# A change to a kernel

A Trainium2 kernel in raw Bass. Each change is traced through the code before it is run; then its result is given, and at the end why.

## The inputs

From the reference program:

~~~python
kernel_name = 'mk_xattn_ffn_d2_seqx_r4_407cd9'
~~~

The reference program's inputs, by name, type and shape:

~~~text
x: float32 [2, 1024, 256]
ctx_1024: float32 [2, 77, 256]
L0_xattn_w_q: float32 [256, 256]
L0_xattn_w_kv: float32 [256, 32]
L0_xattn_w_concat: float32 [256, 256]
L0_ffn_router_w: float32 [8, 256]
L0_ffn_gate_w: float32 [8, 1024, 256]
L0_ffn_up_w: float32 [8, 1024, 256]
L0_ffn_down_w: float32 [8, 256, 1024]
L1_xattn_Wq: float32 [256, 256]
L1_xattn_bq: float32 [256]
L1_xattn_Wk: float32 [256, 256]
L1_xattn_bk: float32 [256]
L1_xattn_Wv: float32 [256, 256]
L1_xattn_bv: float32 [256]
L1_ffn_gate_w: float32 [8, 256]
L1_ffn_w1: float32 [8, 256, 256]
L1_ffn_w2: float32 [8, 256, 256]
L1_ffn_w3: float32 [8, 256, 256]
L1_ffn_w1s: float32 [1, 256, 256]
L1_ffn_w2s: float32 [1, 256, 256]
L1_ffn_w3s: float32 [1, 256, 256]
~~~

## The kernel

This version passes the check below. Parts that the changes do not touch are left out, as marked.

~~~python
import numpy as np
import concourse.bass as bass
from concourse import mybir
from contextlib import ExitStack
P = 128
D = 256
KC = D // P
BATCH, SEQ, NKEY = 2, 1024, 77
NT = BATCH * SEQ // P
GT = 4
NG = NT // GT
GW = GT * P
HEADS, DH = 16, 16
# ... lines 14 to 17 left out
UW = HU * NKEY
KD = 72
NW = -(-UW // P)
# ... lines 21 to 30 left out
E = 8
# ... lines 32 to 35 left out
SPAN = (2, 2, 1, 2, 2, 1, 2, 1) * 3
T0 = len(SPAN)
PAIRS, SINGLES = SPAN.count(2), SPAN.count(1)
BLOCKS = 2 * PAIRS + SINGLES
assert BLOCKS == (NT * P * 2 + E * (P - 1)) // P and SINGLES > E
SLOT = [SPAN[:t].count(2) if SPAN[t] == 2 else PAIRS + SPAN[:t].count(1) for t in range(T0)]
COL = [2 * s if s < PAIRS else PAIRS + s for s in SLOT]
COLS = BLOCKS + BLOCKS % 2
RING = 4
XRING = 8
TL = 4
AHEAD = 8
TOP = 2
# ... lines 49 to 52 left out
NB0 = 6
# ... lines 54 to 68 left out
def build_program(nc, A):
# ... lines 70 to 73 left out
    with ctx:
        sem = lambda name: ctx.enter_context(nc.semaphore(name))
# ... lines 76 to 88 left out
        lane1 = sb("lane1", [P, 1])
# ... lines 90 to 95 left out
        ones = sb("ones", [P, P])
# ... lines 97 to 123 left out
        def norm_set(n, x, t_hi, t_lo):
            d = {k: sb(f"{k}_{n}", shape) for k, shape in (("st", [P, GT, 6]), ("mv", [P, GT, 2]), ("rs", [P, 2, GT]))}
            d.update(x=x, t_hi=t_hi, t_lo=t_lo)
            d.update({k: sem(f"n{n}_{k}") for k in ("var", "rstd", "xn", "mm", "hi", "lo")})
# ... lines 128 to 133 left out
        nb = norm_set("b", xnb[:, 0:GT, :], None, None)
# ... lines 135 to 141 left out
        top = sb("top", [P, 2, NT])
        oh = sb("oh", [P, 2, NT, E])
        msk = sb("msk", [P, NT + 1, E], bf16)
        tmp3 = sb("tmp3", [P, NT, E])
        picked = sb("picked", [P, 2, NT, E])
        n_e = sb("n_e", [P, E])
# ... lines 148 to 165 left out
        eid = [sb(f"eid{n}", [1, T0], i32) for n in range(2)]
# ... lines 167 to 170 left out
        wsum = sb("wsum", [P, E])
# ... lines 172 to 205 left out
        oh_a = sb("oh_a", [P, 2, NT // TL, COLS, TL], bf16, rt)
        oha = sb("oha", [P, 2, 2, NT // TL, COLS, TL], bf16, rt)
# ... lines 208 to 232 left out
        def shared_part(h, g):
            at = slice(0, 2) if g == NG - 1 else slice(2, 4)
# ... lines 235 to 247 left out
        def landed_late(g, c):
            if g < 2:
                return xnb[:, (TOP * g + c) * GT:(TOP * g + c + 1) * GT, :]
            return wr[:, TOP * (g - 2) + c, :].rearrange("p (t d) -> p t d", d=D)
        ps = ctx.enter_context(nc.psum_tensor("ps", [P, 8, 512], f32))
        x_first, x_in, c_in, w_in0, wc_in, l1_in, ws_in = sem("x_first"), sem("x_in"), sem("c_in"), sem("w_in0"), sem("wc_in"), sem("l1_in"), sem("ws_in")
# ... lines 254 to 263 left out
        cc_mm, x1_ok, xn_st, ht_mm = (sem(n) for n in ("cc_mm", "x1_ok", "xn_st", "ht_mm"))
        lg_mm, lg_ok = sem("lg_mm"), sem("lg_ok")
# ... lines 266 to 272 stand in the diff
        lt_mm, lt_cp, st_mm, x2d_ok = sem("lt_mm"), sem("lt_cp"), sem("st_mm"), sem("x2d_ok")
        yl_in, x2_ok, x5_ok = [sem(f"yl_in{b}") for b in range(NG)], sem("x2_ok"), sem("x5_ok")
        l_max, l_exp, p1_mm, p1_ok, o1_mm, x3_ok, t1_ok, x3n_ok = (sem(n) for n in (
            "l_max", "l_exp", "p1_mm", "p1_ok", "o1_mm", "x3_ok", "t1_ok", "x3n_ok"))
        sgu_mm, ss_ok, shf_ok, sh_hi, sh_lo, sd_mm, so_ok, so_st = (sem(n) for n in (
            "sgu_mm", "ss_ok", "shf_ok", "sh_hi", "sh_lo", "sd_mm", "so_ok", "so_st"))
        def ffn_sems(n):
            d = {k: sem(f"f{n}_{k}") for k in ("w_hi", "w_lo", "xt_mm", "xt_hi", "xt_lo", "gu_mm",
                                               "silu", "h_mul", "h_hi", "h_lo", "d_mm", "y_ok")}
            if n == 0:
                d.update({k: [sem(f"f{n}_{k}{p}") for p in range(2)] for k in ("x_in", "y_st")})
            return d
        f0, f1 = ffn_sems(0), ffn_sems(1)
        x1_in, y1_st = [sem(f"x1_in{k}") for k in range(XRING)], [sem(f"y1_st{k}") for k in range(RING)]
        w_in = [sem(f"w_in_{b}") for b in range(NB0)]
# ... lines 288 to 292 left out
        def mm(out, w, x, start, stop):
            return nc.tensor.matmul(out, w, x, start=start, stop=stop, skip_group_check=True)
# ... lines 295 to 305 left out
            return last
        def chosen(r, k):
# ... lines 308 to 314 stand in the diff
            return 3 * (g % 2)
        def slot_of(u):
# ... lines 317 to 373 left out
        def bank_free(engine, kind, n):
            k = turns.index((kind, n)) - len(POOLED)
            if k >= 0:
                engine.wait_ge({"x": na["lo"], "q": q_ls, "m": mx_ok, "t": mt_ok, "d": rb_ok, "c": x1_ok,
# ... lines 378 to 398 left out
        def moved(t):
            return 16 * sum(SPAN[k] for k in range(t % 2, t + 1, 2))
# ... lines 401 to 403 left out
        def _(sp):
            def load_x(g):
                sp.dma_start(x_all[:, g * GT:(g + 1) * GT, :], A["x"][:, g * GT:(g + 1) * GT, :]
                             ).then_inc(x_in if g else x_first, 16)
            sp.dma_start(ctxT[:, :, :], A["ctxT"]).then_inc(c_in, 16)
            sp.dma_start(wkv[:, :, :], A["wkv"]).then_inc(c_in, 16)
            load_x(0)
            sp.dma_start(wraw[:, :, :], A["wq"]).then_inc(w_in0, 16)
            for g in range(1, NG):
                load_x(g)
            sp.dma_start(wraw2[:, :, :], A["wc"]).then_inc(wc_in, 16)
            sp.dma_start(rw[:, :, :, :], A["rw"]).then_inc(wc_in, 16)
            for dst, name in ((w1k, "w1k"), (w1qT, "w1qT"), (w1v, "w1v")):
                sp.dma_start(dst[:, :, :], A[name]).then_inc(l1_in, 16)
            sp.dma_start(bk[:, :], A["bk"]).then_inc(l1_in, 16)
            sp.dma_start(bq[:, :], A["bq"]).then_inc(l1_in, 16)
            sp.dma_start(bv[:, :], A["bv"]).then_inc(l1_in, 16)
            sp.wait_ge(ident_ok, 1)
            sp.dma_start(y0_d[0:TOP * NT * P, :].rearrange("(a p) d -> p a d", p=P),
                         zrow[:, :].rearrange("p (o d) -> p o d", o=1).to_broadcast([P, TOP * NT, D])).then_inc(l1_in, 16)
            with sp.Fori(0, NG) as g:
                sp.wait_ge(nb["xn"], g + 1)
                sp.dma_start(rows(xn_d, g), nb["x"][:, :, :]).then_inc(xn_st, 16)
                sp.dma_start(rows(xn_d, g + NG), nb["x"][:, :, :]).then_inc(xn_st, 16)
            sp.wait_ge(r0["eid"], 1)
            def load0(t, b, e):
                if t:
                    sp.wait_ge(f0["w_lo"], parted(t - 1, b))
# ... lines 432 to 437 stand in the diff
            def load_y(y_d, g, landing):
                for c in range(TOP):
                    sp.dma_start(landing(g, c), rows(y_d, c * NG + g)).then_inc(yl_in[g], 16)
            for t in (T0 - 2, T0 - 3):
                sp.wait_ge(f0["y_st"][t % 2], moved(t))
            sp.wait_ge(f0["w_lo"], parted(T0 - 1, G0 - 1))
            for g in range(2):
                load_y(y0_d, g, landed_last)
            sp.wait_ge(f0["w_lo"], parted(T0 - 1, NB0 - 1))
            sp.wait_ge(f0["xt_mm"], T0)
            for g in range(2, NG):
                load_y(y0_d, g, landed_last)
# ... lines 450 to 457 stand in the diff
                    sp.dma_start(wr[:, 2 * (t % 2) + b, 0:n], A[name][ds(e * P, P), :]).then_inc(w_in[2 * (t % 2) + b], 16)
            def store_scaled(g, c):
                last = g == NG - 1
                sp.wait_ge(x3n_ok if last else xs_ok, 2 + c if last else TOP * g + c + 1)
                sp.dma_start(rows(xm_d, c * NG + g), xnb[:, g * GT:(g + 1) * GT, :] if c else once[g][:, :, :]).then_inc(xn_st, 16)
            store_scaled(0, 0)
            store_scaled(0, 1)
# ... lines 465 to 475 stand in the diff
            for t in range(T0 - RING, T0):
                sp.wait_ge(y1_st[t % RING], ring_sum(t, RING))
            for g in range(NG):
                load_y(y1_d, g, landed_late)
            for g in range(NG):
                sp.wait_ge(x5_ok, g + 1)
                sp.dma_start(rows(out_d, g), group(x_all, g)).then_inc(so_st, 16)
            for s, v in ((so_st, 16 * NG), (xn_st, 64 * NG)):
                sp.wait_ge(s, v)
        @block.gpsimd
        def _(pool):
            g = nc.gpsimd
            ch = Count(pool_ch)
            def link(ins):
                ins.then_inc(ch.sem, 1)
                pool.wait_ge(ch.sem, ch.up())
# ... lines 492 to 497 left out
            link(g.memset(ones[:, :], 1.0))
# ... lines 499 to 549 left out
            g.iota(pad1[:, :], pattern=[[P, COLS]], base=TOP * NT * P + 1, channel_multiplier=1, **io).then_inc(const_ok, 1)
# ... lines 551 to 590 left out
            def gather(t, src, f, col, n, span):
                for half in range(span):
                    alone(pool)
                    pool.indirect_dma_start(xr[:, t % 2, half, :], None, src,
                                            bass.IndirectOffsetOnAxis(ap=gat[n][:, col + half:col + half + 1], axis=0)
                                            ).then_inc(f["x_in"][t % 2], 16)
# ... lines 597 to 601 left out
            pool.wait_ge(r0["tab"], 1)
# ... lines 603 to 605 left out
            pool.wait_ge(r0["tab"], 2)
            for t in range(T0):
                if t + 2 < T0:
                    pool.wait_ge(f0["xt_mm"], t + 1)
                    pool.wait_ge(f0["x_in"][t % 2], moved(t))
# ... lines 611 to 614 left out
                if t >= 2:
                    pool.wait_ge(f0["y_st"][t % 2], moved(t - 2))
# ... lines 617 to 632 left out
            def last_rows():
                q, mv, rs = NG - 1, mv1["b"], rs1["b"]
                pool.wait_ge(nb["rstd"], 2 * NG)
# ... lines 636 to 640 left out
                pool.wait_ge(r1["top"], at(r1, "top") + 2)
                for c in range(TOP):
                    if c:
                        pool.wait_ge(nb["mm"], KC * NG)
# ... lines 645 to 663 left out
            pool.wait_ge(r1["tab"], at(r1, "tab") + 1)
# ... lines 665 to 681 left out
            pool.wait_ge(r1["tab"], at(r1, "tab") + 2)
# ... lines 683 to 687 left out
        def _(act):
# ... lines 689 to 691 left out
            def split_hi(n, k, b0, to=None):
                for c in range(KC):
                    act.wait_ge(n["mm"], KC * k + c + 1)
                    copy((to or n)["t_hi"][:, c, :], ps[:, b0 + c, :]).then_inc(n["hi"], 1)
# ... lines 696 to 702 left out
            def rows_hi(g):
                if g >= 1:
                    act.wait_ge(q_mm, KC * g)
                for c in range(KC):
                    act.wait_ge(na["mm"], KC * g + c + 1)
                    copy(na["t_hi"][:, c, :], ps[:, bank_of("x", KC * g + c + 1), :]).then_inc(na["hi"], 1)
# ... lines 709 to 739 left out
            def exponents(r, k):
                act.wait_ge(r["sub"], at(r, "sub") + k + 1)
                ts = chosen(r, k)
                s.activation(ex[:, ts, :], pr[:, ts, :], ACT.Exp).then_inc(r["exp"], 1)
# ... lines 744 to 753 left out
            for b in range(SG * (NG + 2)):
# ... lines 755 to 781 left out
                if b < NBLK:
# ... lines 783 to 789 left out
                    s.activation(p_hi[0:w, b % 4, :], ps[0:w, b % 2, :], ACT.Exp, scale=DH ** -0.5).then_inc(p_ex, 1)
# ... lines 791 to 807 left out
            for j in range(GT):
                t = (NG - 1) * GT + j
                ins = s.activation(nb["x"][:, j, :], x_all[:, t, :], ACT.Identity, bias=nm1[:, 0, j:j + 1],
                                   scale=nb["rs"][:, (NG - 1) % 2, j:j + 1])
            ins.then_inc(nb["xn"], 1)
# ... lines 813 to 821 left out
            def y0(t):
                if t >= 2:
                    act.wait_ge(f0["y_st"][t % 2], moved(t - 2))
                if t == 0:
                    act.wait_ge(mw_ok, 1)
                for half in range(SPAN[t]):
                    act.wait_ge(f0["d_mm"], halves(t, half))
                    s.activation(ye[:, t % 2, half, :], ps[:, 4 + half, 0:D], ACT.Copy,
                                 scale=mw_t[:, SLOT[t]:SLOT[t] + 1]).then_inc(f0["y_ok"], 1)
# ... lines 831 to 874 left out
                    w0_hi(t + 1, 1)
# ... lines 876 to 881 stand in the diff
            for t in range(T0):
                (single0, pair0)[SPAN[t] - 1](t)
            def last_hi(t):
                act.wait_ge(f0["y_st"][t % 2], moved(t - 2))
                act.wait_ge(f0["d_mm"], halves(t, 0))
                mean = mw_t[:, SLOT[t]:SLOT[t] + 1]
                s.activation(ye[:, t % 2, 0, :], ps[:, 4, 0:D], ACT.Copy, scale=mean)
                s.activation(y_hi, ps[:, 4, 0:D], ACT.Copy, scale=mean).then_inc(f0["y_ok"], 1)
# ... lines 890 to 922 left out
            def normed_rows(g):
                act.wait_ge(nm_ok, g + 1)
                for j in range(GT):
                    ins = s.activation(xnb[:, g * GT + j, :], x_all[:, g * GT + j, :], ACT.Identity, bias=nm1[:, g, j:j + 1],
                                       scale=rs1["b"][:, g, j:j + 1])
                ins.then_inc(nb["xn"], 1)
            def normed_turned(g):
                if g >= 2:
                    act.wait_ge(lt_mm, NG + g + 1)
                for c in range(KC):
                    act.wait_ge(nb["mm"], KC * g + c + 1)
                    copy((tb_hi[:, g - 2, c, :] if g >= 2 else tn32[:, g, c, :]), ps[:, banks_turned(g) + c, :]).then_inc(nb["hi"], 1)
# ... lines 935 to 939 left out
            def gate_shared(g, i):
                act.wait_ge(sgu_mm, KC * g + i + 1)
                if g:
                    act.wait_ge(shf_ok, KC * (g - 1) + i + 1)
                s.activation(sgs[:, i, :], ps[:, bank_shared(g, i, 0), :], ACT.Silu).then_inc(ss_ok, 1)
            def shared_hi(g):
                for i in range(KC):
                    act.wait_ge(shf_ok, KC * g + i + 1)
# ... lines 948 to 952 left out
            def scaled(g, c):
                act.wait_ge(r1["top"], at(r1, "top") + g // 2 + 1)
                if c:
                    act.wait_ge(nb["mm"], KC * (g + 1))
                else:
                    act.wait_ge(nb["xn"], NG + g + 1)
                for j in range(GT):
                    t = g * GT + j
                    ins = s.activation(xnb[:, t, :] if c else once[g][:, j, :], xnb[:, t, :], ACT.Copy, scale=top[:, c, t:t + 1])
                ins.then_inc(xs_ok, 1)
# ... lines 963 to 982 left out
            exponents(r1, 0)
# ... lines 984 to 986 left out
            copy_logits1(3)
# ... lines 988 to 1006 stand in the diff
                copy(xe_hi[:, t % 2, :, 0:n], ps[:, 6 + t % 2, 0:KC * n].rearrange("p (c n) -> p c n", c=KC)
                     ).then_inc(f1["xt_hi"], 1)
# ... lines 1009 to 1013 left out
            def tile1(t):
# ... lines 1015 to 1017 left out
                if t == 0:
                    x1_hi(1)
                elif t + 2 < T0:
                    x1_hi(t + 2)
# ... lines 1022 to 1027 left out
                if t + 2 < T0:
                    w1_hi(t + 2, 0)
                if t:
                    y1(t - 1)
                if t + 1 < T0:
                    w1_hi(t + 1, 1)
                if t == 0:
                    x1_hi(2)
                    shared_hi(1)
# ... lines 1037 to 1044 stand in the diff
            for g in (2, 3):
                for i in range(KC):
                    gate_shared(g, i)
                shared_hi(g)
        @block.vector
        def _(dve):
            v = nc.vector
            ch = Count(dve_ch)
            def link(ins):
                ins.then_inc(ch.sem, 1)
                dve.wait_ge(ch.sem, ch.up())
            def sub(o, a, b):
# ... lines 1057 to 1072 left out
            def split_lo(n, k, b0, to=None):
                d = to or n
                for c in range(KC):
                    dve.wait_ge(n["hi"], KC * k + c + 1)
                    sub(d["t_lo"][:, c, :], ps[:, b0 + c, :], d["t_hi"][:, c, :]).then_inc(n["lo"], 1)
# ... lines 1078 to 1096 left out
            sub(wq_lo[:, :, :], wraw[:, :, :], wq_hi[:, :, :]).then_inc(ws0_lo, 1)
            def block_values(b):
                dve.wait_ge(const_ok, 3)
                dve.wait_ge(kv_mm, b + 2)
                for j in range(NW):
                    at, w = (b * NW + j) * DH, min(P, UW - P * j)
# ... lines 1103 to 1106 left out
            def block_lo(b):
                dve.wait_ge(kv_hi, b + 2)
                sub(v_lo[:, b, :, :], vraw[:, b, :, :], v_hi[:, b, :, :]).then_inc(kv_lo, 1)
            def rows_lo(g):
                for c in range(KC):
                    dve.wait_ge(na["hi"], KC * g + c + 1)
                    sub(na["t_lo"][:, c, :], ps[:, bank_of("x", KC * g + c + 1), :], na["t_hi"][:, c, :]
                        ).then_inc(na["lo"], 1)
# ... lines 1115 to 1150 left out
            def exceed(r, k):
                ts = chosen(r, k)
                link(v.tensor_reduce(mx[:, ts], lg[:, ts, :], AX.X, ALU.max))
                sub(pr[:, ts, :], lg[:, ts, :], b_tile(mx[:, ts])).then_inc(r["sub"], 1)
            def choose_first(r, k):
                ts = chosen(r, k)
                dve.wait_ge(r["sub"], at(r, "sub") + k + 1)
# ... lines 1158 to 1160 left out
            def choose_second(r, k):
                ts = chosen(r, k)
                dve.wait_ge(r["exp"], at(r, "exp") + k + 1)
# ... lines 1164 to 1169 left out
                v.tensor_tensor(msk[:, ts, :], oh[:, 0, ts, :], oh[:, 1, ts, :], ALU.add).then_inc(r["msk"], 1)
            def scores_of(r, k):
# ... lines 1172 to 1174 left out
                v.tensor_tensor(top[:, 1, ts], top[:, 1, ts], top[:, 0, ts], ALU.mult).then_inc(r["top"], 1)
# ... lines 1176 to 1180 left out
            def keep_logits(g):
                dve.wait_ge(lg_mm, g + 1)
                dve.wait_ge(nb["rstd"], g + 1)
                v.tensor_tensor(lg[:, g * GT:(g + 1) * GT, :],
                                ps[:, bank_of("l", g + 1), 0:P].rearrange("p (t e) -> p t e", t=GT)[:, :, 0:E],
                                b_tile(nb["rs"][:, g % 2, :]), ALU.mult).then_inc(lg_ok, 1)
# ... lines 1187 to 1199 left out
            dve.wait_ge(x_in, 16 * (NG - 1))
# ... lines 1201 to 1215 left out
            for b in range(SG * (NG + 2)):
# ... lines 1217 to 1275 left out
                if b == 7:
                    dve.wait_ge(ws0_hi, 2)
                    sub(wc_lo[:, :, :], wraw2[:, :, :], wc_hi[:, :, :]).then_inc(ws0_lo, 1)
# ... lines 1279 to 1293 left out
            def place(n, r):
                counted = ps[:, (0, 6)[n], 0:(NT + 1) * E].rearrange("p (t e) -> p t e", e=E)
                dve.wait_ge(r["mm"], at(r, "mm") + 1)
# ... lines 1297 to 1308 left out
                v.tensor_scalar(eid[n][:, :], eid_f[0:1, :], -float(E - 1), None, ALU.add).then_inc(r["eid"], 1)
                v.tensor_scalar(from_e[:, :], cum_b[:, 0, :], float(FT), None, ALU.mult)
                link(sub(d_e[:, :], cum_b[:, 0, :], n_b[:, 0, :]))
                link(sub(move_e[:, :], n_b[:, 1, :], cum_b[:, 1, :]))
# ... lines 1313 to 1327 left out
                    return a.rearrange("p (h o t) -> p h o t", o=1, t=TL).to_broadcast([P, NT // TL, n, TL])
                def places(n):
# ... lines 1330 to 1338 stand in the diff
                found = ps[:, (2, 6)[n], 256:256 + 2 * COLS].rearrange("p (k q) -> p k q", k=2)
                dve.wait_ge(r["inv"], at(r, "inv") + 1)
                link(v.tensor_copy(fnd[:, :], found[:, 0, :]))
                link(v.scalar_tensor_tensor(fnd[:, :], found[:, 1, :], float(P), fnd[:, :], ALU.mult, ALU.add))
                v.tensor_scalar(gat[n][:, 0:COLS], fnd[:, :], -1.0, 0.0, ALU.add, ALU.max).then_inc(r["tab"], 1)
# ... lines 1344 to 1350 stand in the diff
                link(v.tensor_tensor(key[:, :, :], oh[:, 0, :, :], b_tile(wts[:, 0, :]), ALU.mult))
                link(v.tensor_tensor(tmp3[:, :, :], oh[:, 1, :, :], b_tile(wts[:, 1, :]), ALU.mult))
                link(v.tensor_tensor(key[:, :, :], key[:, :, :], tmp3[:, :, :], ALU.add))
                v.tensor_reduce(wsum[:, :], key[:, :, :].rearrange("p t e -> p e t"), AX.X, ALU.add).then_inc(ws_ok, 1)
            def mean_weights():
                dve.wait_ge(ws_mm, 1)
                link(v.tensor_scalar(d_e[:, :], n_e[:, :], 1.0, None, ALU.max))
                link(v.reciprocal(d_e[:, :], d_e[:, :]))
                link(v.tensor_tensor(mw_e[:, :], ps[:, 7, 0:E], d_e[:, :], ALU.mult))
                link(v.tensor_tensor(cmp_m[:, :, :], iota_m[:, :, :], b_tile(eid_f[:, :]), ALU.is_equal))
                link(v.tensor_tensor(cmp_m[:, :, :], cmp_m[:, :, :], b_row(mw_e[:, :], T0), ALU.mult))
                v.tensor_reduce(mw_t[:, :], cmp_m[:, :, :], AX.X, ALU.add).then_inc(mw_ok, 1)
            dve.wait_ge(lg_ok, NG)
            exceed(r0, 1)
            v.scalar_tensor_tensor(nm1[:, 0, :], nb["mv"][:, :, 0], -1.0, nb["rs"][:, (NG - 1) % 2, :], ALU.mult, ALU.mult
                                   ).then_inc(nm0_ok, 1)
            choose(r0, 1)
            place(0, r0)
            def w0_lo(t, b):
# ... lines 1370 to 1378 stand in the diff
                sub(xe_lo[:, t % 2, :, 0:n], ps[:, 6 + t % 2, 0:KC * n].rearrange("p (c n) -> p c n", c=KC),
                    xe_hi[:, t % 2, :, 0:n]).then_inc(f0["xt_lo"], 1)
            def turned_h_lo(t, k):
                dve.wait_ge(f0["h_hi"], parts_of(t, k))
                sub(h_lo[:, k, :, :].rearrange("p c n -> p (c n)"), ps[:, (5, 6 + t % 2)[k], :],
                    h_hi[:, k, :, :].rearrange("p c n -> p (c n)")).then_inc(f0["h_lo"], 1)
            def pair0(t):
                after = t > 0 and SPAN[t - 1] == 1
                for q in range(G0):
                    dve.wait_ge(f0["silu"], G0 * t + q + 1)
                    v.tensor_tensor(hf[:, q % 2, :], ps[:, 2 + q % 2, :], sg[:, q % 2, :], ALU.mult).then_inc(f0["h_mul"], 1)
                    if after and q == 0:
                        w0_lo(t, 2)
                    if after and q in (1, 2):
                        w0_lo(t, 3 + q)
                    if not after and q < 2:
                        w0_lo(t + 1, q)
                    if q == 2 and not after:
                        w0_lo(t + 1, 2)
                    if q == 3 and after:
                        w0_lo(t + 1, 2)
# ... lines 1400 to 1405 stand in the diff
                        w0_lo(t + 1, q - 1)
                w0_lo(t + 1, 3)
                x_lo0(t + 1)
                if SPAN[t + 1] == 2:
                    w0_lo(t + 1, 4)
                    w0_lo(t + 1, 5)
# ... lines 1412 to 1421 left out
            def single0(t):
                on = t + 1 < T0
                for q in range(G0):
# ... lines 1425 to 1427 left out
                    if q < 2:
                        w0_lo(t, 4 + q)
                    if q == 2:
                        turned_h_lo(t, 0)
                        if on:
                            w0_lo(t + 1, 0)
                if on:
                    x_lo0(t + 1)
                else:
                    places_last(0)
# ... lines 1438 to 1448 stand in the diff
                dve.wait_ge(yl_in[g], 32)
                x2g = x_all[:, g * GT:(g + 1) * GT, :]
                for c in range(TOP):
                    link(v.tensor_tensor(x2g, x2g, landed_last(g, c), ALU.add))
            def last_lo(t):
                dve.wait_ge(f0["y_ok"], halves(t, 0))
                sub(y_lo, ye[:, t % 2, 0, :], y_hi).then_inc(f0["h_lo"], 1)
# ... lines 1456 to 1478 left out
            def shift_of(g):
                dve.wait_ge(nb["rstd"], NG + g + 1)
# ... lines 1481 to 1502 left out
            def normed_lo(g):
                for c in range(KC):
                    dve.wait_ge(nb["hi"], KC * g + c + 1)
                    sub(tb_lo[g - 2][:, c, :], ps[:, banks_turned(g) + c, :], tb_hi[:, g - 2, c, :]).then_inc(nb["lo"], 1)
            def keep_logits1(g):
                dve.wait_ge(lg_mm, NG + g + 1)
                dve.wait_ge(nb["rstd"], NG + g + 1)
                v.tensor_tensor(group(lg, g), ps[:, 7, 0:P].rearrange("p (t e) -> p t e", t=GT)[:, :, 0:E],
                                b_tile(rs1["b"][:, g, :]), ALU.mult).then_inc(lg_ok, 1)
            def gated(g, parts=range(KC)):
                for i in parts:
                    dve.wait_ge(ss_ok, KC * g + i + 1)
                    if g >= 1:
                        dve.wait_ge(sh_lo, KC * (g - 1) + i + 1)
                    v.tensor_tensor(hfs[:, i, :], ps[:, bank_shared(g, i, 1), :], sgs[:, i, :], ALU.mult).then_inc(shf_ok, 1)
            def shared_lo(g):
                for i in range(KC):
                    dve.wait_ge(sh_hi, KC * g + i + 1)
                    sub(shared_part(h_lo, g)[:, i, :], hfs[:, i, :], shared_part(h_hi, g)[:, i, :]).then_inc(sh_lo, 1)
# ... lines 1522 to 1545 left out
            statistics1(nb, "b", 1)
# ... lines 1547 to 1550 left out
            exceed(r1, 0)
            statistics1(nb, "b", 2)
            shift_of(1)
            residual1(3)
            choose_first(r1, 0)
            keep_logits1(2)
            shift_of(2)
            statistics1(nb, "b", 3)
            choose_second(r1, 0)
            keep_logits1(3)
            dve.wait_ge(lg_ok, 2 * NG)
            exceed(r1, 1)
            scores_of(r1, 0)
            choose(r1, 1)
            place(1, r1)
            def w1_lo(t, b):
                p, n = t % 2, (WB, WB // 2)[b]
                dve.wait_ge((f1["w_hi"], wd_hi)[b], t + 1)
# ... lines 1569 to 1578 stand in the diff
                n = SPAN[t] * P
                dve.wait_ge(f1["xt_hi"], t + 1)
                sub(xe_lo[:, t % 2, :, 0:n], ps[:, 6 + t % 2, 0:KC * n].rearrange("p (c n) -> p c n", c=KC),
                    xe_hi[:, t % 2, :, 0:n]).then_inc(f1["xt_lo"], 1)
            def tile1(t):
# ... lines 1584 to 1590 left out
                elif t + 2 < T0:
                    x1_lo(t + 2)
                dve.wait_ge(f1["h_hi"], t + 1)
                if SPAN[t] == 2:
                    sub(h_lo[:, p, :, :].rearrange("p c n -> p (c n)"), hf[:, p, :],
                        h_hi[:, p, :, :].rearrange("p c n -> p (c n)")).then_inc(f1["h_lo"], 1)
                else:
                    sub(h_lo[:, p, :, 0:P], ps[:, 2 * p + 1, 0:2 * P].rearrange("p (c n) -> p c n", c=2),
# ... lines 1599 to 1606 left out
                    x1_lo(2)
                    shared_lo(1)
# ... lines 1609 to 1617 stand in the diff
            def add_last(g):
                dve.wait_ge(yl_in[g], 64)
# ... lines 1620 to 1622 left out
            gated(2)
            shared_lo(2)
            gated(3, (0,))
            add_last(0)
            gated(3, (1,))
# ... lines 1628 to 1635 left out
        def _(pe):
# ... lines 1637 to 1650 left out
            def block_rows(b):
                pe.wait_ge(ctx_ok, 1)
                for j in range(NW):
                    at, w = (b * NW + j) * DH, min(P, UW - P * j)
# ... lines 1655 to 1690 left out
            def queries(g, c):
                n = KC * g + c + 1
                pe.wait_ge(na["lo"], KC * (g + 1))
# ... lines 1694 to 1725 left out
            def idle_products0(k):
                for _ in range(k):
                    mm(ps[:, 4, :], na["t_hi"][:, 0, 0:P], na["t_hi"][:, 0, :], True, True)
# ... lines 1729 to 1742 left out
            def concat(g, half):
# ... lines 1744 to 1747 left out
                for j in range(2):
                    at = slice((2 * half + j) * P, (2 * half + j + 1) * P)
# ... lines 1750 to 1811 left out
            def count(r, b, part):
# ... lines 1813 to 1815 left out
                pe.wait_ge(r["msk"], at(r, "msk") + part + 1)
# ... lines 1817 to 1825 left out
            for b in range(SG * (NG + 2)):
# ... lines 1827 to 1888 left out
                if b == SG * (NG + 1) + 7:
# ... lines 1890 to 1896 stand in the diff
                ins.then_inc(r["inv"], 1)
            idle_products0(12)
# ... lines 1899 to 1905 stand in the diff
                for c in range(KC):
# ... lines 1907 to 1910 left out
            def gate_up(wb, bg, bu, p):
                for which, bk_ in ((0, bg), (1, bu)):
                    for j in range(2):
                        cols = [slice(c * 512 + which * 256 + j * P, c * 512 + which * 256 + (j + 1) * P) for c in range(KC)]
# ... lines 1915 to 1918 left out
            def down(k, half, wb, start, stop, row=None):
                q, j = k // 2 if row is None else row, k % 2
# ... lines 1921 to 1958 left out
            def pair0(t):
                for q in range(G0):
# ... lines 1961 to 1966 stand in the diff
                for part in (range(0, 6), range(6, 8)):
# ... lines 1968 to 1974 left out
            def single0(t):
# ... lines 1976 to 1980 left out
                    transpose0(t + 1)
# ... lines 1982 to 1989 stand in the diff
            pe.wait_ge(vg_hi, 1 + KC)
# ... lines 1991 to 2042 left out
            def turn_normed1(g):
                if g == NG - 1:
                    pe.wait_ge(x3n_ok, 1)
                else:
                    pe.wait_ge(nb["xn"], NG + g + 1)
                if g >= 2:
                    pe.wait_ge(nb["hi"], KC * (g - 1))
                else:
                    pe.wait_ge(x3_ok, GT * (NG + g - 1))
                for c in range(KC):
                    for j in range(GT):
                        ins = T.transpose(ps[:, banks_turned(g) + c, j * P:(j + 1) * P], xnb[:, g * GT + j, c * P:(c + 1) * P], ident[:, :])
# ... lines 2055 to 2071 stand in the diff
                            ins = mm(out, ws32[which][:, k, at], tn32[:, g, k, :], k == 0, k == KC - 1)
                    else:
                        ins = mm3(out, [(ws_hi[:, which, k, at], ws_lo[:, which, k, at], tb_hi[:, g - 2, k, :], tb_lo[g - 2][:, k, :])
                                        for k in range(KC)])
                    if which:
                        ins.then_inc(sgu_mm, 1)
# ... lines 2078 to 2085 stand in the diff
                        pe.wait_ge(f1["y_ok"], 1)
                elif g == 2:
# ... lines 2088 to 2124 left out
            turn_raw1(3)
            turn_normed1(1)
# ... lines 2127 to 2142 stand in the diff
                for c in range(KC):
                    for half in range(SPAN[t]):
                        ins = T.transpose(ps[:, 6 + t % 2, c * n + half * P:c * n + (half + 1) * P],
                                          x_ring(t, half)[:, c * P:(c + 1) * P], ident[:, :])
                ins.then_inc(f1["xt_mm"], 1)
            def gate_up1(t, then=None):
                p = t % 2
                pe.wait_ge(f1["xt_lo"], t + 1)
                pe.wait_ge(f1["w_lo"], t + 1)
                if t >= 2:
                    pe.wait_ge(f1["h_mul"], t - 1)
                if SPAN[t] == 2:
                    ins = gate_up(2 * p, 2 * p, 2 * p + 1, p)
                else:
                    cols = [slice(c * 2 * D, (c + 1) * 2 * D) for c in range(KC)]
                    ins = mm3x(ps[:, 2 * p, :], [(xe_hi[:, p, c, 0:P], xe_lo[:, p, c, 0:P],
                                                  w_hi[:, 2 * p, cols[c]], w_lo[:, 2 * p, cols[c]]) for c in range(KC)])
                ins.then_inc(f1["gu_mm"], 1)
                if (then or t + 2) < T0:
                    transpose1(then or t + 2)
# ... lines 2163 to 2168 left out
            def down1(t):
# ... lines 2170 to 2174 left out
                for half in range(SPAN[t]):
                    out, hs = ps[:, 4 + p, half * D:(half + 1) * D], slice(half * P, (half + 1) * P)
                    ins = mm3x(out, [(h_hi[:, p, j, hs], h_lo[:, p, j, hs],
                                      w_hi[:, 2 * p + 1, j * D:(j + 1) * D], w_lo[:, 2 * p + 1, j * D:(j + 1) * D])
# ... lines 2179 to 2190 stand in the diff
            transpose1(3)
            shared_down(1, 0)
            gate_up1(2)
# ... lines 2194 to 2197 left out
            gate_up1(3)
            pe.wait_ge(so_ok, 4)
            down1(2)
            for t in range(4, T0):
                gate_up1(t)
# ... lines 2203 to 2206 left out
            shared(2, 0)
            shared(2, 1)
            shared(3, 0)
            shared(3, 1)
# ... lines 2211 to 2256 left out
~~~

## The check

Each version is built for the chip and then run in the instruction-level simulator with its race detector on. The run must end, and the outputs must be finite and agree with the reference within bounds. A version can fail by a data race, a semaphore race, a deadlock, NaN or inf, wrong values, a read of memory that it has not written, or a refusal by the build. The simulator fills memory that was never written with NaN and refuses most reads of bytes that still belong to an earlier tile. The race detector takes semaphore waits and drains, with what follows from them, as order. Queue order serves between TensorE's matmuls and transposes, except in the row-tile case below; on another engine it does not order a compute instruction's write after an earlier compute instruction's read, whatever the distance. It also counts as data races, when nothing orders them, two engines on one PSUM bank and 32-partition quadrant, reads included; two matmuls from different row tiles of one tiling mode into one bank and quadrant; and two Pool instructions in which different Q7 cores both read or both write the same 16 partitions, the cores being counted from each operand's start partition. A wait on an engine's compute instruction covers its earlier compute instructions. Most reads of SBUF or PSUM bytes last written under another tensor's name are refused, padding included.

## Change 1, to the kernel above

~~~diff
--- before.py
+++ after.py
@@ -266,7 +266,7 @@
         rw_mm, rw_ok, nm0_ok, raw_mm, t32_ok = sem("rw_mm"), sem("rw_ok"), sem("nm0_ok"), sem("raw_mm"), sem("t32_ok")
         r0 = {k: sem(f"r_{k}") for k in ("sub", "exp", "msk", "mm", "hot", "inv", "eid", "tab", "top")}
         r1 = dict(r0)
-        FIRST_ROUTE = dict(sub=2, exp=2, msk=2, mm=1, hot=2, inv=1, eid=1, tab=2, top=0)
+        FIRST_ROUTE = dict(sub=2, exp=4, msk=2, mm=1, hot=3, inv=1, eid=1, tab=2, top=0)
         def at(r, k):
             return FIRST_ROUTE[k] if r is r1 else 0
         ws_ok, ws_mm, mw_ok = sem("ws_ok"), sem("ws_mm"), sem("mw_ok")
@@ -308,7 +308,7 @@
             cut = NT // 2 if r is r1 else NT - GT
             return (slice(0, cut), slice(cut, NT))[k]
         def bank_shared(g, i, which):
-            return (((2, 5), (7, 0)), ((3, 4), (2, 5)), ((0, 1), (2, 3)), ((0, 1), (2, 3)))[g][i][which]
+            return (((2, 5), (7, 2)), ((7, 5), (2, 7)), ((0, 1), (2, 3)), ((0, 1), (2, 3)))[g][i][which]
         def bank_down(g, h):
             return 5 - h if g == 1 else 6 + h if g == NG - 1 else 4 + h
         def banks_turned(g):
@@ -432,6 +432,8 @@
                 sp.dma_start(wr[:, b, :], A["w0"][ds(e * (NB0 * P) + b * P, P), :]).then_inc(w_in[b], 16)
             expert = {}
             for t, b in turns_w:
+                if (t, b) == (1, 0):
+                    sp.wait_ge(f0["x_in"][0], moved(0))
                 if t not in expert:
                     expert[t] = sp.value_load(eid[0][0:1, SLOT[t]:SLOT[t] + 1], min_val=0, max_val=E - 1)
                 load0(t, b, expert[t])
@@ -450,8 +452,11 @@
             sp.wait_ge(f0["gu_mm"], G0 * T0)
             for w in range(3):
                 sp.dma_start(ws32[w], A["ws"][:, w, :, :]).then_inc(ws_in, 16)
-            def load1(t):
-                e = sp.value_load(eid[1][0:1, SLOT[t]:SLOT[t] + 1], min_val=0, max_val=E - 1)
+            def first_expert():
+                return sp.value_load(eid[1][0:1, SLOT[0]:SLOT[0] + 1], min_val=0, max_val=E - 1)
+            def load1(t, e=None):
+                if e is None:
+                    e = sp.value_load(eid[1][0:1, SLOT[t]:SLOT[t] + 1], min_val=0, max_val=E - 1)
                 for b, (name, n, lo) in enumerate((("w1gu", WB, f1["w_lo"]), ("w1d", WB // 2, wd_lo))):
                     if t >= 2:
                         sp.wait_ge(lo, t - 1)
@@ -465,11 +470,12 @@
             store_scaled(1, 0)
             store_scaled(3, 0)
             store_scaled(1, 1)
+            sp.wait_ge(r1["eid"], at(r1, "eid") + 1)
+            e_first = first_expert()
             store_scaled(2, 0)
-            sp.wait_ge(r1["eid"], at(r1, "eid") + 1)
-            load1(0)
             store_scaled(3, 1)
             store_scaled(2, 1)
+            load1(0, e_first)
             for t in range(1, T0):
                 load1(t)
             sp.wait_ge(wd_lo, T0)
@@ -876,6 +882,13 @@
             def turned_h_hi(t, k):
                 act.wait_ge(ht_mm, 2 * SPAN[:t].count(1) + k + 1)
                 copy(h_hi[:, k, :, :].rearrange("p c n -> p (c n)"), ps[:, (5, 6 + t % 2)[k], :]).then_inc(f0["h_hi"], 1)
+            def lanes():
+                act.wait_ge(r0["hot"], 1)
+                for c in range(2):
+                    s.activation(oha[:, c, 0, :, :, :].rearrange("p h q t -> p (h q t)"),
+                                 oh_a[:, c, :, :, :].rearrange("p h q t -> p (h q t)"), ACT.Copy, scale=lane1[:, 0:1]
+                                 ).then_inc(r0["exp"], 1)
+            lanes()
             for b in range(NB0):
                 w0_hi(0, b)
             x_hi0(0)
@@ -988,19 +1001,22 @@
             normed_turned(1)
             exponents(r1, 1)
             normed_rows(2)
-            for k in range(TOP * (NG - 1)):
-                scaled(k // TOP, k % TOP)
+            scaled(0, 0)
+            scaled(0, 1)
+            scaled(1, 0)
+            gate_shared(0, 0)
+            scaled(1, 1)
+            scaled(2, 0)
+            scaled(2, 1)
             normed_turned(2)
             normed_turned(3)
+            gate_shared(0, 1)
             def w1_hi(t, b):
                 p, n = t % 2, (WB, WB // 2)[b]
                 act.wait_ge(w_in[2 * p + b], 16 * (T0 + t // 2 + 1))
                 copy(w_hi[:, 2 * p + b, 0:n], wr[:, 2 * p + b, 0:n]).then_inc((f1["w_hi"], wd_hi)[b], 1)
-            for i in range(KC):
-                gate_shared(0, i)
             w1_hi(0, 0)
             w1_hi(0, 1)
-            w1_hi(1, 0)
             def x1_hi(t):
                 n = SPAN[t] * P
                 act.wait_ge(f1["xt_mm"], t + 1)
@@ -1037,8 +1053,9 @@
             act.wait_ge(r1["inv"], at(r1, "inv") + 1)
             shared_hi(0)
             gate_shared(1, 0)
+            x1_hi(0)
+            w1_hi(1, 0)
             gate_shared(1, 1)
-            x1_hi(0)
             for t in range(T0):
                 tile1(t)
             y1(T0 - 1)
@@ -1330,9 +1347,14 @@
                     return iota_q[:, 0:n, :].rearrange("p (o q) t -> p o q t", o=1).to_broadcast([P, NT // TL, n, TL])
                 for c in range(2):
                     ins = v.tensor_tensor(oh_a[:, c, :, :, :], places(COLS), turned_row(sa_f[:, c, :], COLS), ALU.is_equal)
-                link(ins)
+                if n:
+                    link(ins)
+                else:
+                    ins.then_inc(r["hot"], 1)
+                    dve.wait_ge(r["hot"], 1)
                 for c in range(2):
-                    v.tensor_scalar(oha[:, c, 0, :, :, :], oh_a[:, c, :, :, :], lane1[:, 0:1], None, ALU.mult)
+                    if n:
+                        v.tensor_scalar(oha[:, c, 0, :, :, :], oh_a[:, c, :, :, :], lane1[:, 0:1], None, ALU.mult)
                     v.tensor_tensor(oha[:, c, 1, :, :, :], oh_a[:, c, :, :, :], turned_row(turn_q[:, c, :], COLS), ALU.mult)
                     v.tensor_tensor(ohb[:, c, :, :, :], places(P), turned_row(sb_f[:, c, :], P), ALU.is_equal).then_inc(r["hot"], 1)
             def tables(n, r):
@@ -1344,7 +1366,6 @@
                 link(v.scalar_tensor_tensor(unused[:, :], fnd[:, :], 0.0, pad1[:, :], ALU.is_equal, ALU.mult))
                 v.scalar_tensor_tensor(sca[n][:, 0:COLS], fnd[:, :], -1.0, unused[:, :], ALU.add, ALU.add).then_inc(r["tab"], 1)
             def sum_weights():
-                v.tensor_copy(n_e[:, :], ps[:, 0, NT * E:(NT + 1) * E])
                 link(v.tensor_scalar(mx[:, :], top[:, 1, :], 1.0, None, ALU.add))
                 link(v.reciprocal(wts[:, 0, :], mx[:, :]))
                 link(v.tensor_tensor(wts[:, 1, :], top[:, 1, :], wts[:, 0, :], ALU.mult))
@@ -1370,9 +1391,8 @@
                 dve.wait_ge(f0["w_hi"], parted(t, b))
                 sub(w_lo[:, b, :], wr[:, b, :], w_hi[:, b, :]).then_inc(f0["w_lo"], 1)
             w0_lo(0, 0)
-            w0_lo(0, 1)
             tables(0, r0)
-            sum_weights()
+            v.tensor_copy(n_e[:, :], ps[:, 0, NT * E:(NT + 1) * E])
             def x_lo0(t):
                 n = SPAN[t] * P
                 dve.wait_ge(f0["xt_hi"], t + 1)
@@ -1400,6 +1420,8 @@
                     dve.wait_ge(f0["h_hi"], parts_of(t, q))
                     sub(h_lo[:, q, :, :].rearrange("p c n -> p (c n)"), hf[:, q % 2, :],
                         h_hi[:, q, :, :].rearrange("p c n -> p (c n)")).then_inc(f0["h_lo"], 1)
+                    if t == 0 and q in (1, 2):
+                        (sum_weights, mean_weights)[q - 1]()
                     if after and q == 0:
                         w0_lo(t, 3)
                     if after and q in (1, 2):
@@ -1438,11 +1460,11 @@
                 turned_h_lo(t, 1)
                 if on:
                     w0_lo(t + 1, 1)
+            dve.wait_ge(f0["x_in"][0], moved(0))
+            w0_lo(0, 1)
+            x_lo0(0)
             for b in range(2, NB0):
                 w0_lo(0, b)
-                if b == NB0 - 2:
-                    x_lo0(0)
-            mean_weights()
             for t in range(T0):
                 (single0, pair0)[SPAN[t] - 1](t)
             def add_rows(g):
@@ -1569,10 +1591,8 @@
                 sub(w_lo[:, 2 * p + b, 0:n], wr[:, 2 * p + b, 0:n], w_hi[:, 2 * p + b, 0:n]
                     ).then_inc((f1["w_lo"], wd_lo)[b], 1)
             tables(1, r1)
-            gated(0, (0,))
+            gated(0)
             normed_lo(2)
-            normed_lo(3)
-            gated(0, (1,))
             w1_lo(0, 0)
             w1_lo(0, 1)
             def x1_lo(t):
@@ -1609,9 +1629,9 @@
                 if t in (1, 2):
                     add_shared(1, (t - 1,))
             shared_lo(0)
-            gated(1, (0,))
             x1_lo(0)
-            gated(1, (1,))
+            gated(1)
+            normed_lo(3)
             dve.wait_ge(sgu_mm, KC * 2)
             for t in range(T0):
                 tile1(t)
@@ -1890,7 +1910,9 @@
                     count(r0, 0, 0)
             def invert(r, n, b):
                 for c in range(2):
-                    pe.wait_ge(r["hot"], at(r, "hot") + c + 1)
+                    pe.wait_ge(r["hot"], at(r, "hot") + c + (1 if r is r1 else 2))
+                    if r is r0:
+                        pe.wait_ge(r["exp"], 3 + c)
                     for t in range(NT):
                         ins = mm(ps[:, b, 256:256 + 2 * COLS], ohb[:, c, t // TL, :, t % TL], oha[:, c, :, t // TL, :, t % TL],
                                  t == 0 and c == 0, t == NT - 1 and c == 1)
@@ -1899,7 +1921,7 @@
             count(r0, 0, 1)
             idle_products0(36)
             invert(r0, 0, 2)
-            idle_products0(26)
+            idle_products0(24)
             def transpose0(t):
                 pe.wait_ge(f0["x_in"][t % 2], moved(t))
                 n = SPAN[t] * P
@@ -1961,6 +1983,11 @@
                     gate_up0(t, q)
                     if q == 0 and t and SPAN[t - 1] == 1:
                         down_single(t - 1, 1)
+                    if t == 0 and q == 1:
+                        pe.wait_ge(ws_ok, 1)
+                        mm(ps[:, 7, 0:E], ones[:, :], wsum[:, :], True, True).then_inc(ws_mm, 1)
+                if t == 0:
+                    pe.wait_ge(mw_ok, 1)
                 transpose0(t + 1)
                 if t:
                     pe.wait_ge(f0["y_ok"], halves(t - 1))
@@ -1982,8 +2009,7 @@
                 down_single(t, 0)
                 turn_h(t, 1)
             transpose0(0)
-            pe.wait_ge(ws_ok, 1)
-            mm(ps[:, 7, 0:E], ones[:, :], wsum[:, :], True, True).then_inc(ws_mm, 1)
+            idle_products0(4)
             for t in range(T0):
                 (single0, pair0)[SPAN[t] - 1](t)
             down_single(T0 - 1, 1)
@@ -2055,17 +2081,20 @@
                     ins.then_inc(nb["mm"], 1)
             def shared(g, i, parts=range(2)):
                 if g == 0 and i == 0:
+                    pe.wait_ge(nb["hi"], KC)
+                elif g == 1 and i == 0:
                     pe.wait_ge(nb["hi"], KC * 2)
-                elif g == 1 and i == 0:
-                    pe.wait_ge(nb["lo"], KC * 2)
+                    pe.wait_ge(ss_ok, 2)
                 elif g == 1:
-                    pe.wait_ge(shf_ok, 1)
+                    pe.wait_ge(shf_ok, 2)
                 elif g:
                     pe.wait_ge(shf_ok, KC * (g - 1) + i + 1)
                 at = slice(i * P, (i + 1) * P)
                 for which in parts:
                     if g == 0 and i and which:
-                        pe.wait_ge(nb["lo"], KC)
+                        pe.wait_ge(ss_ok, 1)
+                    if g == 1 and which:
+                        pe.wait_ge((ss_ok, shf_ok)[1 - i], (3, 1)[1 - i])
                     out = ps[:, bank_shared(g, i, which), :]
                     if g < 2:
                         for k in range(KC):
@@ -2078,8 +2107,10 @@
             def shared_down(g, h):
                 pe.wait_ge(sh_lo, KC * (g + 1))
                 pe.wait_ge(ws0_lo, 3)
-                if g == 0:
-                    pe.wait_ge(shf_ok, KC + 1 + h)
+                if g == 0 and h == 0:
+                    pe.wait_ge(nb["lo"], KC * 2)
+                elif g == 0:
+                    pe.wait_ge(shf_ok, KC + 1)
                 elif g == 1:
                     pe.wait_ge(so_ok, 2)
                     if h:
@@ -2127,16 +2158,14 @@
             logits(1, 3, 6)
             logits_turned(1, 3, 7)
             count(r1, 6, 0)
+            shared(0, 0, range(1))
             count(r1, 6, 1)
             turn_normed1(2)
             turn_normed1(3)
-            pe.wait_ge(r1["eid"], at(r1, "eid") + 1)
-            shared(0, 0)
-            shared(0, 1, range(1))
+            shared(0, 0, range(1, 2))
+            shared(0, 1)
             invert(r1, 1, 6)
-            shared(0, 1, range(1, 2))
             shared(1, 0)
-            shared(1, 1)
             def transpose1(t):
                 pe.wait_ge(x1_in[t % XRING], ring_sum(t, XRING))
                 n = SPAN[t] * P
@@ -2179,12 +2208,15 @@
                                      for j in range(2)])
                 ins.then_inc(f1["d_mm"], 1)
             pe.wait_ge(r1["tab"], at(r1, "tab") + 2)
+            shared(1, 1, range(1))
             transpose1(0)
-            pe.wait_ge(shf_ok, KC)
-            gate_up1(0, 1)
+            shared(1, 1, range(1, 2))
+            pe.wait_ge(nb["lo"], KC)
+            gate_up1(0, T0)
+            pe.wait_ge(shf_ok, KC * 2)
+            transpose1(1)
             shared_down(0, 0)
             shared_down(0, 1)
-            pe.wait_ge(shf_ok, KC * 2)
             gate_up1(1, 2)
             pe.wait_ge(so_ok, 1)
             down1(0)
~~~

### Trace

1. Hunks in order.
- FIRST_ROUTE: exp 2 to 4, hot 2 to 3.
- bank_shared: group 0 is (2,5),(7,2); group 1 is (7,5),(2,7).
- SP waits `x_in[0]` before load (1,0); `e_first` is read early and load1(0) goes after the stores.
- ACT gains `lanes()`; scaled, gate_shared, x1_hi(0) and w1_hi(1,0) are reordered.
- DVE: `hot` replaces a link for r0; the lane product goes for n=0; the `n_e` copy leaves sum_weights; sum_weights and mean_weights move into pair0(0); w0_lo(0,1), x_lo0(0), gated and normed_lo(3) move.
- PE: invert waits, idle counts, the weight-sum matmul, the shared parts and their waits, transpose1(1), and the `eid` wait removed.

2. Counts. r0 `exp`: two exponents calls plus two lanes copies make 4. r0 `hot`: one after oh_a, two with ohb, so 3. r1 then waits exp 5 and 6, hot 4 and 5. PE in r0 waits hot 2 with exp 3 for c=0, hot 3 with exp 4 for c=1. Each semaphore has one raising engine, so no foreign increment meets a wait.

3. Lanes. ACT waits hot 1, on the second oh_a product, which covers the first. It writes `oha[:, c, 0]`; DVE writes `oha[:, c, 1]`, disjoint bytes. Is ACT legal with a [P,1] fp32 scale into bf16 SBUF? The Trainium skill's ScalarE page allows pointer scales, and lane numbers up to 128 are exact in bf16. Can r1 rewrite oh_a under ACT's read? choose_second(r1, 0) waits exp 5, past lanes. Closed. Who orders lane1's writer? DVE has waited const_ok for block_values before hot 1; whether that covers lane1's write rests on left-out lines.

4. First weights. moved(0) is 32. Pool issues gather 2 on `x_in[0]` only after waiting moved(0), so 32 has one meaning. Does the SP wait form a cycle? gather 0 needs tab 1, from tables(0) after w0_lo(0,0), whose load precedes (1,0). No. DVE's w_lo order stays 0 to 5, so parted values hold. x_lo0(0) needs ACT past all six w0_hi, as before, when it stood ahead of w0_lo(0,5).

5. `n_e` reads bank 0 right after tables(0). gate_up0 writes later, after xt_lo, which DVE raises after that copy. Its read in mean_weights comes after several DVE links, which cover it.

6. Weight sum. At q=1 PE issues gate_up0(0,1), then waits ws_ok. DVE reaches sum_weights after h_lo of q=1, needing silu 2, h_hi of part 1 and w0_lo(1,1); each can follow from gate_up0(0,1), already issued. The sum goes to bank 7. DVE at q=2 needs gate_up0(0,2), issued after the sum, then waits ws_mm and reads bank 7. PE waits mw_ok before transpose0(1) rewrites bank 7, after issuing all four gate_up0. Is there a cycle through ACT? Only if x_hi0(1) stood before h_hi of part 2; ACT's pair0 body is left out and DVE's counterpart has x_lo0 after the parts. y0(0) needs mw_ok and d_mm; no printed line puts it earlier.

7. Four idle products now follow transpose0(0), reading na t_hi and writing bank 4. xt_mm no longer covers them, so x_hi0(0) may write xe_hi beside that read. The overlap question lies in left-out allocations; no printed line shows na t_hi sharing bytes. down in bank 4 is PE queue order, and its readers wait d_mm.

8. Shared gate (0,0) in bank 2 follows count(r1,6,0). It needs nb hi 2, tn32 of group 0. msk at+1 puts DVE past residual1(3), and the logits of group 3 have consumed ACT's copies, so earlier bank-2 reads appear done. The ws_in wait for ws32 is not in printed lines. Up (0,0) is bank 5; sgu_mm becomes 1.

9. ACT gate_shared(0,0) now stands before scaled(1,1). PE must first pass msk at+2, turn_normed1(2) (xn NG+3, hi 2) and (3) (x3n_ok 1, hi 4). ACT has issued exponents(r1,1), normed_rows(2) and normed_turned(1) already. Pool's first x3n_ok depends on rstd 8. No cycle.

10. Bank reuse:
- gate (0,1) into bank 7: logits there were read by keep_logits1(3), before msk at+2.
- up (0,1) into bank 2: ss_ok 1, ACT's read of gate (0,0).
- gate (1,0) into 7: ss_ok 2.
- up (1,0) into 5: shf_ok 1.
- gate (1,1) into 2: shf_ok 2.
- up (1,1) into 7: the tuple for i=1 gives ss_ok 3.
Every tenant's reader is named.

11. Does removing the eid wait expose bank 6? invert waits hot at+1, raised by place(1, r1), after place's counted reads. transpose1(0) into bank 6 follows tab at+2, past DVE's `found` reads. Closed.

12. Deadlock walk. invert needs hot; DVE tables(1) then gated(0) gives shf 1 and 2 with ss 1 and 2. ACT's gate_shared(0,1) follows normed_turned(3), needing nb mm 8, already issued. ACT then does w1_hi(0,*), needing load1(0): SP needs xs_ok 6 and x3n_ok 3, neither behind PE's later work. shared_hi(0), then gate_shared(1,0) with sgu 3 gives ss 3 and releases up (1,1). x1_hi(0) needs transpose1(0), issued before that up. w1_hi(1,0) needs load1(1), which has no lo wait. gate_shared(1,1) gets sgu 4.

13. gate_up1(0, T0) writes banks 0,1 after nb lo 2, normed_lo(2)'s reads there. `then` = T0 suppresses its transpose. shf_ok 4 is DVE past gated(1), so transpose1(1) into bank 7 is clear. shared_down(0,0) in bank 4 waits nb lo 4 (normed_lo(3) reads 3,4); (0,1) in bank 5 waits shf 3. gate_up1(1) takes 2,3: gate (1,1) read by shf 4, bank 3 by lo 4. DVE reaches normed_lo(3) after x1_lo(0) and gated(1), both available.

14. SP: e_first follows eid 2; store thresholds are unchanged, and xn_st still totals 128 + 128 = 256 = 64*NG.

15. Weighed: no printed line breaks. The riskiest new access is up (1,1) into bank 7 beside ACT's gate read, closed by the ss_ok 3 wait. Left-out aliasing of na t_hi and the ws32 arrival keep some doubt. The forecast is a pass.

Verdict before the run: it passes the check (chance of passing: 77 in 100).

### Result

The version passed the check.

## Why change 1 passed

A near version failed with a semaphore race:

~~~text
SemaphoreRace: PE (I-8020) waits for semaphore $170 r_hot >= 4, which can be met by DVE (I-5447) (incremented it to 1), DVE (I-5450) (incremented it to 2), DVE (I-5452) (incremented it to 3), Activation (I-3562) (incremented it to 4) and also by DVE (I-5447) (incremented it to 1), DVE (I-5450) (incremented it to 2), Activation (I-3562) (incremented it to 4), Activation (I-3563) (incremented it to 5): on hardware the wait may pass after either.
~~~

From that version to this one:

~~~diff
--- before.py
+++ after.py
@@ -267,5 +267,5 @@
         r0 = {k: sem(f"r_{k}") for k in ("sub", "exp", "msk", "mm", "hot", "inv", "eid", "tab", "top")}
         r1 = dict(r0)
-        FIRST_ROUTE = dict(sub=2, exp=2, msk=2, mm=1, hot=5, inv=1, eid=1, tab=2, top=0)
+        FIRST_ROUTE = dict(sub=2, exp=4, msk=2, mm=1, hot=3, inv=1, eid=1, tab=2, top=0)
         def at(r, k):
             return FIRST_ROUTE[k] if r is r1 else 0
@@ -888,5 +888,5 @@
                     s.activation(oha[:, c, 0, :, :, :].rearrange("p h q t -> p (h q t)"),
                                  oh_a[:, c, :, :, :].rearrange("p h q t -> p (h q t)"), ACT.Copy, scale=lane1[:, 0:1]
-                                 ).then_inc(r0["hot"], 1)
+                                 ).then_inc(r0["exp"], 1)
             lanes()
             for b in range(NB0):
@@ -1911,5 +1911,7 @@
             def invert(r, n, b):
                 for c in range(2):
-                    pe.wait_ge(r["hot"], at(r, "hot") + c + (1 if r is r1 else 4))
+                    pe.wait_ge(r["hot"], at(r, "hot") + c + (1 if r is r1 else 2))
+                    if r is r0:
+                        pe.wait_ge(r["exp"], 3 + c)
                     for t in range(NT):
                         ins = mm(ps[:, b, 256:256 + 2 * COLS], ohb[:, c, t // TL, :, t % TL], oha[:, c, :, t // TL, :, t % TL],
~~~

`invert(r0, 0, 2)` needs work from two engines: DVE's `ohb` and turn rows, and ACT's `lanes()` copies into `oha[:, c, 0]`. Here DVE alone raises `r0["hot"]` (to 3), and ACT alone raises `r0["exp"]` (two exponents, then two lanes copies, to 4). For c = 0, PE waits hot 2 and `pe.wait_ge(r["exp"], 3 + c)`, which is 3. For c = 1 it waits 3 and 4. Each value has one possible set of increments, since each engine raises its own semaphore in its own order. `FIRST_ROUTE` moves with this, to `exp=4, hot=3`, so r1's waits begin at exp 5 and hot 4.

The near version put ACT's two copies on `r0["hot"]` and waited `c + 4`. Its `r_hot >= 4` could be met by three DVE increments and one of ACT's, or by two DVE increments and both of ACT's, as the message lists. The deciding rule comes from the message: a wait must not be satisfiable by different increments. By the printed code, either set already covers everything that c = 0 reads, because only a c = 1 product can be missing. The near version's ambiguity therefore shows no stale read. Its behaviour on a chip was not run.

The trace in hindsight. The forecast was right. Step 2 decided it: it counted exp to 4 and hot to 3, and noted "Each semaphore has one raising engine", which is exactly what the near version broke. Step 10's "Every tenant's reader is named" is false: it lists six uses, and the first shared use of bank 5, up (0,0), is not among them. Its earlier tenant's reader is named nowhere. Step 13's banks for `normed_lo(2)` and `normed_lo(3)` rest on the printed body of `banks_turned`. Steps 3, 7 and 8 rest on left-out lines for what covers lane1's write, the memory behind na t_hi, and the ws32 wait. The pass settles these for the simulator's check only.

To carry over. When a change moves part of a product to another engine, check that its completions do not join a semaphore which the first engine also raises, where a wait takes an intermediate value, unless each increment that the wait does not count is ordered after the wait or after the increments that it counts. Then recount the base that later users of each semaphore add, here `FIRST_ROUTE`.
